# A change to a kernel

A Trainium2 kernel in raw Bass. Each change is traced through the code before it is run; then its result is given, and at the end why.

## The inputs

From the reference program:

~~~python
kernel_name = 'mk_sandwich_d1_jaxref_r2_826f98'
_drawn_inputs = setup_inputs
def setup_inputs(seed: int=0):
    np.random.seed(seed)
    _w = jnp.asarray
    def _L0_attn_setup():
        import math
        import jax, jax.numpy as jnp
        import numpy as np
        N_HEAD = 16
        STEP_DIM = 4
        def _make_mask(T):
            m = jnp.tril(jnp.ones((T, T), dtype=jnp.float32))
            cols = jnp.arange(T)
            keep_col = cols % STEP_DIM != STEP_DIM - 1
            return m * keep_col[None, :].astype(jnp.float32)
        key = jax.random.key(seed)
        ks = jax.random.split(key, 9)
        B, T, C = (2, 1024, 512)
        s = 1.0 / math.sqrt(C)
        return {'x': jax.random.normal(ks[0], (B, T, C), dtype=jnp.float32), 'Wq': jax.random.normal(ks[1], (C, C), dtype=jnp.float32) * s, 'bq': jnp.zeros((C,), dtype=jnp.float32), 'Wk': jax.random.normal(ks[2], (C, C), dtype=jnp.float32) * s, 'bk': jnp.zeros((C,), dtype=jnp.float32), 'Wv': jax.random.normal(ks[3], (C, C), dtype=jnp.float32) * s, 'bv': jnp.zeros((C,), dtype=jnp.float32), 'Wp': jax.random.normal(ks[4], (C, C), dtype=jnp.float32) * s, 'bp': jnp.zeros((C,), dtype=jnp.float32)}
    _L0_attn_in = _L0_attn_setup()
    def _L0_ffn_setup():
        import jax, jax.numpy as jnp
        import numpy as np
        NUM_OPS, B, T, D = (8, 8, 256, 512)
        key = jax.random.key(seed)
        k1, k2, k3, k4 = jax.random.split(key, 4)
        x = jax.random.normal(k1, (B, T, D), dtype=jnp.float32)
        W = jax.random.normal(k2, (NUM_OPS, D, D), dtype=jnp.float32) * 0.02
        b = jnp.zeros((NUM_OPS, D), dtype=jnp.float32)
        logits = 0.001 * jax.random.normal(k3, (NUM_OPS,), dtype=jnp.float32)
        u = jax.random.uniform(k4, (NUM_OPS,), dtype=jnp.float32, minval=1e-06, maxval=1.0 - 1e-06)
        return {'x': x, 'W': W, 'b': b, 'logits': logits, 'u': u}
    _L0_ffn_in = _L0_ffn_setup()
    _d = {'L0_attn_x': _L0_attn_in['x'], 'L0_attn_Wq': _L0_attn_in['Wq'], 'L0_attn_bq': _L0_attn_in['bq'], 'L0_attn_Wk': _L0_attn_in['Wk'], 'L0_attn_bk': _L0_attn_in['bk'], 'L0_attn_Wv': _L0_attn_in['Wv'], 'L0_attn_bv': _L0_attn_in['bv'], 'L0_attn_Wp': _L0_attn_in['Wp'], 'L0_attn_bp': _L0_attn_in['bp'], 'L0_ffn_W': _L0_ffn_in['W'], 'L0_ffn_b': _L0_ffn_in['b'], 'L0_ffn_logits': _L0_ffn_in['logits'], 'L0_ffn_u': _L0_ffn_in['u']}
    _x0 = _d['L0_attn_x']
    _d['L0_attn_x'] = jax.random.normal(jax.random.fold_in(jax.random.key(seed), 1), (4, 2048, 512), dtype=_x0.dtype)
    del _x0
    return _d
def setup_inputs(seed=0):
    import zlib
    import numpy as np
    out = dict(_drawn_inputs(seed))
    spreads = {'L0_attn_bq': (0.0, 0.1),
     'L0_attn_bk': (0.0, 0.1),
     'L0_attn_bv': (0.0, 0.1),
     'L0_attn_bp': (0.0, 0.1),
     'L0_ffn_b': (0.0, 0.1)}
    factors = {}
    for name, (base, spread) in spreads.items():
        noise = np.random.default_rng([zlib.crc32(name.encode()), seed]).standard_normal(out[name].shape)
        drawn = base * np.exp(spread * noise) if base else spread * noise
        out[name] = jnp.asarray(drawn.astype(out[name].dtype))
    for name, factor in factors.items():
        out[name] = (out[name] * factor).astype(out[name].dtype)
    return out
~~~

## The kernel

This version passes the check below. Parts that the changes do not touch are left out, as marked.

~~~python
import concourse.bass as bass
from concourse import mybir
from contextlib import ExitStack
def chunks(w):
    out, at = [], 0
    while w - at > 512:
        n = min(512, w - at - 96)
        out.append((at, n))
        at += n
    out.append((at, w - at))
    return out
def most_chunks(j):
    return max(len(chunks(384 * j + 96 * (r + 1))) for r in range(4))
def width(j, sb):
    return (512, 512, 344, 176)[max(sb - 3 * j + 1, 0)]
def p_blocks(NB, NJ):
    buf, first, before, held = {}, {}, {}, {}
# ... lines 18 to 31 left out
class Order:
    LONG = ((15, 20, 26, 27), (40, 40, 31, 35), (51, 51, 41, 42), (63, 57, 46, 58))
    AHEAD, QK, ROW, V, FINISH, EACH = 45, 25, 30, 25, 12, 6
    SWITCH = 100
    LAG = {"pe": 150, "act": 250, "dve": 220, "gp": 200, "sp": 2600, "hbm": 0}
    ENGINES = "pe", "act", "dve", "gp", "sp", "hbm"
# ... lines 38 to 54 stand in the diff
        return whole + [3 * j + 1, 3 * j + 2] * self.narrow_added(u, g)
    def sum_blocks(self, u, g):
        j = u % self.NJ
# ... lines 58 to 79 stand in the diff
        if not self.BATCH or k or u == 0:
            return [(r, r + 1) for r in range(4)]
        return [(0, 4)]
# ... lines 83 to 85 left out
        self.NJ, self.NU = NJ, NB * NJ
# ... lines 87 to 111 left out
        _, lists, self.bank, self.emptier, self.times = min(plans, key=lambda plan: plan[0])
        self.pe, self.act, self.dve, self.gp, self.sp, self.hbm = (lists[e] for e in self.ENGINES)
    def add(self, engine, rank, ns, name, needs=(), takes=()):
        self.steps[engine, *name] = (rank, ns, needs, takes)
# ... lines 116 to 124 left out
    def startup(self):
        add = self.add
# ... lines 127 to 140 left out
        for n, at in enumerate((-89, -100, -1.9, -1.85, 0.1)):
# ... lines 142 to 147 left out
        for n, at in enumerate((-87, -1.8, 0.2)):
# ... lines 149 to 153 left out
        for n, at in ((1, -60), (0, -59.5)):
# ... lines 155 to 157 left out
        for n, at in ((2, -1.5), (3, 0.3), (4, 0.4)):
            add("act", at, 2000, ("whigh", n), [("dve", "scales", 2 if n == 4 else 1)])
            add("dve", at, 2400, ("wlow", n), [("act", "whigh", n)])
        add("dve", 0.3, 500, ("fold", 0), [("hbm", "land", "b"), ("dve", "wlow", 1, 0)])
        add("pe", 0.3, 3500, ("fold",), [("dve", "fold", 0), ("act", "centre", 3), ("dve", "wlow", 0, 3)], [("psW", ("dve", "fold", 1))])
        add("dve", 0.3, 600, ("fold", 1), [("pe", "fold"), ("hbm", "land", "b")])
# ... lines 164 to 171 stand in the diff
        r0, r1 = self.batch(k, u, r)
        if r == r1 - 1:
            self.add("gp", rank, 600, ("rstd", k, u, r0), [("dve", "stats", k, u, i) for i in range(r0, r1)] + [("dve", "consts")])
        done = ("gp", "rstd", k, u, r0)
# ... lines 176 to 186 left out
    def turn(self, k, u, r, rank, after, before=()):
        add = self.add
# ... lines 189 to 193 left out
    def emptying(self, job):
        return ("dve", "join", 1 if job[0] == "p" else 3, *job[1:]) if job[0] in "pf" else ("act", "evac", job)
    def project(self, job, rank, n, ns, needs):
# ... lines 197 to 203 stand in the diff
            return
        self.add("act", rank, ns, ("evac", job), [("pe", "proj", job, 3)],
                 [("SC2", ("gp", "rest", job))] if job[0] in "qk" else [])
    def front(self, u):
        add, NJ, j = self.add, self.NJ, u % self.NJ
# ... lines 209 to 216 left out
        for mt in range(4):
            for which in "kq":
                job = (which, u, mt)
# ... lines 220 to 236 left out
    def attend(self, u):
        add, j = self.add, u % self.NJ
        last = 3 * j + 2
        for g in range(4):
# ... lines 241 to 253 left out
            add("sp", s - 0.2, 1300, ("shift", u, g), [("sp", "turn_m", u, g)]
                + [("pe", "score", u - 1, g, 3 * ((u - 1) % self.NJ) + 2, a) for a in range(4) if u])
            blocks = self.sum_blocks(u, g)
            for sb in range(last + 1):
# ... lines 258 to 276 stand in the diff
                if sb in self.added(u, g):
# ... lines 278 to 289 stand in the diff
                w = 512 if sb == "acc" else width(j, sb)
                if sb == "acc":
                    was = self.added(u, g)[-1]
# ... lines 293 to 299 stand in the diff
                before = [("pe", "sum", u, g, sb)]
            add("dve", s + 0.95, 1600, ("invert", u, g), before
# ... lines 302 to 308 left out
        if sb in self.sum_blocks(u, g):
            return "pe", "sum", u, g, sb
        return ("pe", "sum", u, g, "acc") if sb == 0 else (self.adder_on(u, g, sb, a), *self.adder(u, g, sb, a))
    def finish(self, u):
        add, s = self.add, 4 * u + 4
        for r in range(4):
            at = self.place(s, self.FINISH + self.EACH * r)
            n = 4 * u + r
# ... lines 317 to 329 stand in the diff
        left = {key: len(set(step[2])) for key, step in self.steps.items()}
        lists = {e: [] for e in self.ENGINES}
# ... lines 332 to 338 left out
        bank, emptier, held = {}, {}, [(None, None)] * self.BANKS
# ... lines 340 to 401 left out
        for key, step in self.steps.items():
# ... lines 403 to 462 left out
    def wait_ge(self, sem, value):
        if self.seen.get(sem.name, 0) < value:
            self.e.wait_ge(sem, value)
            self.seen[sem.name] = value
def sandwich_block(nc, x, Wq, Wk, Wv, bias, Wp, bp, Wf, bf, logits, uni, cf, cb, out):
    F32 = mybir.dt.float32
    F16 = mybir.dt.float16
# ... lines 470 to 474 left out
    AX = mybir.AxisListType
    RMAX = bass.bass_isa.ReduceOp.max
    NB, T, C = x.shape
    H, D = 16, 32
    NJ = T // 512
    NU = NB * NJ
    MW = 176
    T0 = (0, 168, 336)
# ... lines 483 to 486 left out
    with ctx:
        def sb(name, shape, dt):
            return ctx.enter_context(nc.sbuf_tensor(name, shape, dt))
# ... lines 490 to 493 left out
        V = sb("V", [128, 3 * NJ, 512], F32)
# ... lines 495 to 499 left out
        QKH = sb("QKH", [128, 2, 512], F16)
# ... lines 501 to 503 left out
        P = sb("P", [128, 4, 4, 512], F32)
        OTH = sb("OTH", [128, 4, 512], F16)
# ... lines 506 to 526 stand in the diff
        NHALF = sb("NHALF", [128, 4], F32)
        NM = sb("NM", [128, 2, 2, 4], F32)
        BIA = sb("BIA", [128, 3, 4], F32)
# ... lines 530 to 544 stand in the diff
        IDB = CB[:, 0:128]
        MASKM = CB[:, 128:640]
# ... lines 547 to 554 stand in the diff
            return ctx.enter_context(nc.semaphore(name))
# ... lines 556 to 563 stand in the diff
        d_w = [sem(f"d_w{n}") for n in range(5)]
        d_x = [sem(f"d_x{r}") for r in range(4)]
        d_r = [sem(f"d_r{i}") for i in range(3)]
        d_o = [sem(f"d_o{i}") for i in range(4)]
        d_qk = {w: [sem(f"d_{w}{m}") for m in range(4)] for w in "qk"}
        d_m = [sem(f"d_m{g}") for g in range(4)]
        d_h = sem("d_h")
        d_t = [sem(f"d_t{r}") for r in range(4)]
        d_f = [sem(f"d_f{i}") for i in range(2)]
        PARTS = (((0, 126, 0), (126, 2, 126)), ((0, 1, 128), (1, 126, 129), (127, 1, 255)),
# ... lines 574 to 580 stand in the diff
            for s in steps:
                name, n = signals(s)
# ... lines 583 to 586 left out
        PE = counted(order.pe, lambda s: {
            "proj": ("w", int(s[0] == "proj" and s[2] == 3)), "fold": ("w", 1), "allmax": ("x", 1), "allspread": ("x", 1), "peak": ("m", 1),
            "score": ("qk", 1), "pv": ("pv", 1), "sum": ("u", 1)}[s[0]])
        AC = counted(order.act, lambda s: ({"q": ("q", 2), "k": ("q", 1), "v": ("v", 1)}[s[1][0]] if s[0] == "evac" else
# ... lines 591 to 599 stand in the diff
            "olow": ("o", 1)}[s[0]])
        staged = max(DV[s] for s in (("wlow", 0, 3), ("wlow", 1, 3), ("wlow", 2)))
        q_job = [s[1] for s in order.act if s[0] == "high"]
        q_slot = {s: n for n, s in enumerate(q_job)}
        t_was, held = {}, {}
# ... lines 605 to 611 left out
        p_buf, p_acc, p_prev = p_blocks(NB, NJ)
        def bank(*step):
            return acc[:, order.bank[step], :]
        def emptied(engine, *step):
# ... lines 616 to 619 left out
            if step[0] == "evac":
                return {"q": a_q, "k": a_q, "v": a_v}[step[1][0]], AC[step]
# ... lines 622 to 628 stand in the diff
            return XP[:, n, :, :] if n < 2 else XF[:, n - 2, :, :].rearrange("p (l k) n -> p l (k n)", l=2)
        def yx(u, r):
            n = 4 * u + r
            return YX[:, n % 3, :] if n < 4 * NU - 1 else XR[:, 0, :]
        def resid(u, r):
            return XR[:, (4 * u + r) % 3, :] if u < NU - 1 else XB[:, r, :]
        def resid_in(u, r):
            n = 4 * u + r
            return (d_r[n % 3], 16 * (n // 3 + 1)) if u < NU - 1 else (d_x[r], 16 * (len(PARTS[r]) * NU + 1))
        def summed(u, g, sb_, a):
# ... lines 639 to 646 stand in the diff
        def turned_m(u, g):
            return d_h, 16 * (m_slot[u, g] + 1)
        def normed(k, u, r):
            step = ("norm", k, u, r)
# ... lines 651 to 667 left out
        def _(e):
# ... lines 669 to 672 left out
            for s in order.sp:
# ... lines 674 to 736 left out
                elif kind == "shift":
# ... lines 738 to 742 left out
                    for l in range(2):
                        e.dma_start(QST[96 + l:97 + l, 4 * g:4 * g + 4, :], MROW[16 * l:16 * l + 16, :]).then_inc(d_m[g], 16)
                elif kind == "turn_m":
                    u, g = s[1:]
                    n = 4 * u + g
# ... lines 748 to 754 stand in the diff
                    if u == NU - 1:
                        sp.wait_ge(g_p, GP["low", 1, u, r])
                    else:
                        sp.wait_ge(d_o[n % 3], 16 * (n // 3))
                    e.dma_start(resid(u, r), rows(x, u, r)).then_inc(resid_in(u, r)[0], 16)
# ... lines 760 to 769 left out
        def _(e):
            gp = Lean(e)
            for s in order.gp:
# ... lines 773 to 782 left out
                elif kind == "low":
# ... lines 784 to 788 left out
                    e.tensor_tensor(half[:, 1, :], src, half[:, 0, :], ALU.subtract).then_inc(g_p, 1)
                elif kind == "rest":
                    job = s[1]
                    i, n = q_slot[job] % 2, 384 if job[0] == "k" else 512
                    gp.wait_ge(a_h, AC["high", job])
# ... lines 794 to 808 stand in the diff
                    e.tensor_tensor(OTL[:, g, :], SC[:, 1, :], OTH[:, g, :], ALU.subtract).then_inc(g_o, 1)
        @block.scalar
        def _(e):
            ac = Lean(e)
            factor = None
            for s in order.act:
# ... lines 815 to 863 left out
                elif kind == "evac":
# ... lines 865 to 868 left out
                    if name in "qk":
# ... lines 870 to 873 left out
                        if which:
                            e.activation(SC[:, 2, 0:n], ps[:, 0:n], ACT.Identity, bias=BIS[:, 1, i:i + 1],
                                         scale=CO[:, 1:2]).then_inc(a_q, 1)
                        else:
                            v4 = SC[:, 2, :].rearrange("p (g f) -> p g f", f=4)
                            e.activation(v4[:, :, 0:3], ps[:, 0:384].rearrange("p (g f) -> p g f", f=3), ACT.Identity,
                                         bias=BIS[:, 0, i:i + 1], scale=CO[:, 0:1]).then_inc(a_q, 1)
                            e.activation(v4[:, :, 3:4], ps[:, 384:512].rearrange("p (g f) -> p g f", f=1), ACT.Identity,
                                         bias=BIS[:, 0, i:i + 1], scale=CO[:, 0:1]).then_inc(a_q, 1)
# ... lines 883 to 888 left out
                elif kind == "high":
                    job = s[1]
                    at, n = q_slot[job], 384 if job[0] == "k" else 512
                    ac.wait_ge(a_q, AC["evac", job])
                    if at > 1:
                        was, wu, wm = q_job[at - 2]
                        ac.wait_ge(d_qk[was][wm], 48 * (wu + 1))
                    e.activation(QKH[:, at % 2, 0:n], SC[:, 2, 0:n], ACT.Copy).then_inc(a_h, 1)
# ... lines 897 to 908 stand in the diff
                    t0 = T0[sb_ - 3 * j] if sb_ >= 3 * j else 0
                    if factor is None:
# ... lines 911 to 917 stand in the diff
                        if was[2] in order.sum_blocks(*was[:2]):
                            ac.wait_ge(p_u, PE["sum", *was])
                        elif was[2] == 0:
                            ac.wait_ge(p_u, PE["sum", *was[:2], "acc"])
# ... lines 922 to 925 left out
                    e.activation(P[:, p_buf[u, g, sb_], a, t0:512], bank(*step)[:, t0:512], ACT.Exp,
                                 scale=factor).then_inc(a_e, 1)
# ... lines 928 to 934 left out
        def _(e):
# ... lines 936 to 938 left out
            for s in order.dve:
                kind = s[0]
                if kind == "consts":
                    e.memset(ONES[:, :], 1.0).then_inc(v_c, 1)
                    e.memset(NHALF[:, :], -0.5).then_inc(v_c, 1)
# ... lines 944 to 952 stand in the diff
                    e.max(g8(3), g8(0)).then_inc(v_p, 1)
                    dv.wait_ge(v_p, at + 1)
                    e.tensor_scalar(g8(4), g8(0), G8[0:1, 3, 0:1], None, ALU.subtract, ALU.bypass).then_inc(v_p, 1)
# ... lines 956 to 965 left out
                elif kind == "stats":
                    k, u, r = s[1:]
# ... lines 968 to 975 stand in the diff
                    else:
                        dv.wait_ge(v_j, DV["join", 1, u, r])
                    at = DV[s] - 4
                    e.bn_stats(STA[:, k // 2, r, :], rows_of(k, u, r)[0]).then_inc(v_ln, 1)
                    dv.wait_ge(v_ln, at + 1)
                    e.bn_aggr(MV[:, k // 2, r, :], STA[:, k // 2, r, :]).then_inc(v_ln, 1)
# ... lines 982 to 987 stand in the diff
                    dv.wait_ge(*scaled(k, u, r))
                    e.tensor_scalar(o, i, MV[:, k // 2, r, 0:1], RR[:, k, 1, r:r + 1], ALU.subtract, ALU.mult).then_inc(v_n, 1)
                elif kind == "join":
# ... lines 991 to 996 stand in the diff
                            dv.wait_ge(d_o[0], 16 * len(range(0, 4 * NU - 4, 3)))
                        elif n > 2:
                            dv.wait_ge(v_j, DV["join", 3, *divmod(n - 3, 4)])
# ... lines 1000 to 1002 left out
                    e.scalar_tensor_tensor(out=o, in0=bank("proj", ("p" if k == 1 else "f", u, r), 0),
                                           scalar=RR[:, k, 1, r:r + 1], in1=other, op0=ALU.mult, op1=ALU.add).then_inc(v_j, 1)
# ... lines 1005 to 1010 left out
                elif kind == "peak":
# ... lines 1012 to 1015 left out
                    if ci == len(chunks(384 * j + 96 * (r + 1))) - 1:
                        dv.wait_ge(d_cb, 16)
                        ps = bank(*s)[:, 0:n]
                        e.tensor_tensor_reduce(out=ps, in0=ps, in1=MASKM[:, 512 - n:512], scale=1.0, scalar=-3.0e38,
                                               op0=ALU.add, op1=ALU.max, accum_out=maxima(u, g)[:, r, a, ci:ci + 1]
                                               ).then_inc(v_m, 1)
                        continue
                    e.tensor_reduce(maxima(u, g)[:, r, a, ci:ci + 1], bank(*s)[:, 0:n], AX.X, ALU.max).then_inc(v_m, 1)
# ... lines 1024 to 1030 stand in the diff
                        dv.wait_ge(*emptied(*order.emptier[s]))
# ... lines 1032 to 1053 stand in the diff
                    buf, acc, h = p_buf[u, g, sb_], p_acc[u, g], slice(a0, a0 + n)
                    t0 = T0[sb_ - 3 * j] if sb_ >= 3 * j else 0
                    dv.wait_ge(*made(u, g, sb_, a0, n))
                    dv.wait_ge(*made(u, g, 0, a0, n))
# ... lines 1058 to 1175 left out
                elif kind == "fold" and s[1] == 0:
                    dv.wait_ge(d_b, BIAS)
                    e.tensor_copy(BVB, BIA[:, 2, :].rearrange("p (k o) -> p k o", o=1).broadcast_to([128, 4, 128])
                                  ).then_inc(v_f, 1)
                elif kind == "fold" and s[1] == 1:
                    dv.wait_ge(p_w, PE["fold",])
                    dv.wait_ge(d_bp, 16)
# ... lines 1183 to 1191 stand in the diff
                    e.reciprocal(RC[:, c], CO[:, 3 + n:4 + n]).then_inc(v_f, 1)
# ... lines 1193 to 1214 stand in the diff
            for s in order.pe:
                kind = s[0]
                if order.emptier.get(s):
                    pe.wait_ge(*emptied(*order.emptier[s]))
                if kind == "proj":
                    job, kt = s[1:]
# ... lines 1221 to 1227 stand in the diff
                        ops = WH[:, 1, kt, c], WL[:, 1, kt, c], XTH[:, kt, 0:384], XTL[:, kt, 0:384]
                    elif name == "v":
# ... lines 1230 to 1235 left out
                    if kt == 0:
# ... lines 1237 to 1244 left out
                        else:
                            pe.wait_ge(*turned(2, u, i))
                            pe.wait_ge(v_w, DV["wlow", 4])
                    if name == "p" and u == NU - 1:
                        pe.wait_ge(g_o, GP["olow", u, kt])
# ... lines 1250 to 1259 stand in the diff
                    pe.wait_ge(d_cf, 16)
                    pe.wait_ge(v_p, max([DV["wmax", n] for n in ((0, 1), (2, 3), (4,))[s[1]]] + [DV["bmax",]]))
                    c = WMC[s[1]][2]
                    e.matmul(bank(*s)[0:c.stop - c.start, 0:128], WM[:, c], IDF, start=True, stop=True).then_inc(p_x, 1)
# ... lines 1264 to 1282 left out
                elif kind == "score":
                    u, g, sb_, a = s[1:]
                    j, h = u % NJ, 4 * g + a
                    dg = sb_ - 3 * j
                    t0 = T0[dg] if dg >= 0 else 0
                    pe.wait_ge(g_k, 1)
                    if u:
# ... lines 1290 to 1297 stand in the diff
                elif kind == "pv":
                    u, g, sb_ = s[1:]
                    j = u % NJ
                    t0 = T0[sb_ - 3 * j] if sb_ >= 3 * j else 0
                    first, last = sb_ == 0, sb_ == 3 * j + 2
# ... lines 1303 to 1310 left out
                elif kind == "sum":
                    u, g, sb_ = s[1:]
                    j = u % NJ
                    blocks = order.sum_blocks(u, g)
                    if sb_ == "acc":
                        buf, t0 = p_acc[u, g], 0
                        for a in range(4):
                            pe.wait_ge(*summed(u, g, order.added(u, g)[-1], a))
                    else:
                        buf, t0 = p_buf[u, g, sb_], T0[sb_ - 3 * j] if sb_ >= 3 * j else 0
# ... lines 1321 to 1327 left out
def kernel(**inputs):
# ... lines 1329 to 1335 left out
    def give(name, a):
        arrays[f"in_{name}_dram"] = a
        args.append(nc.dram_tensor(f"in_{name}_dram", a.shape, _mybir.dt.from_np(a.dtype), kind="ExternalInput").ap())
    bias = _np.zeros((128, 3, 4), _np.float32)
# ... lines 1340 to 1353 left out
    for i, t0 in enumerate((0, 168, 336)):
# ... lines 1355 to 1359 left out
    args.append(nc.dram_tensor("out_0_dram", shape, _mybir.dt.float32, kind="ExternalOutput").ap())
# ... lines 1361 to 1363 left out
~~~

## The check

Each version is built for the chip and then run in the instruction-level simulator with its race detector on. The run must end, and the outputs must be finite and agree with the reference within bounds. A version can fail by a data race, a semaphore race, a deadlock, NaN or inf, wrong values, a read of memory that it has not written, or a refusal by the build. The simulator fills memory that was never written with NaN and refuses most reads of bytes that still belong to an earlier tile.

## Change 1, to the kernel above

~~~diff
--- before.py
+++ after.py
@@ -38,17 +38,18 @@
     ROUNDS, WINDOWS = 6, (20000, 30000, 45000, 60000)
     BANKS = 8
     TOGETHER, PATIENCE = 2, 0
-    EXP = 0.833, 93
+    EXP = 0.833, 52
     MOST = {"psX": 2, "psW": 2, "psP": 4, "psM": 3, "psS": 4, "psO": 2, "psU": 2, "psH": 2}
-    TURNS = {"open": 1, "SC2": 1, "QKH": 2, "XP0": 1, "XP1": 1, "XTF": 2, "MHL": 2, "MROW": 1,
+    TURNS = {"open": 1, "SC2": 1, "QKH": 2, "XP0": 1, "XP1": 1, "XTF": 2, "MHL": 1, "MROW": 1,
              "XR": 3, "SC": 1}
-    MASK, NARROW, SQUARE, BATCH, QUADS = False, True, True, True, 2
-    ONPE = (0, 4, 7, 8)
-    ADDED_BY_DVE = ((2, 3), (2, 6), (3, 3), (3, 7))
+    MASKED = (False,) * 4
+    NARROW = (True,) * 4
+    BATCH, QUADS = True, 2
+    ONPE = (0, 4, 6, 7)
     def on_pe(self, u, g, sb):
         return sb >= self.ONPE[u % self.NJ]
     def narrow_added(self, u, g):
-        return self.NARROW and not (u == self.NU - 1 and g == 3)
+        return self.NARROW[u % self.NJ]
     def added(self, u, g):
         j = u % self.NJ
         whole = [s for s in range(1, 3 * j + 1) if not self.on_pe(u, g, s)]
@@ -58,22 +59,18 @@
         whole = [s for s in range(1, 3 * j + 1) if self.on_pe(u, g, s)]
         if self.narrow_added(u, g):
             return whole + ["acc"]
-        return whole + (["acc"] if j else [0]) + [3 * j + 1, 3 * j + 2]
+        return whole + (["acc"] if self.added(u, g) else [0]) + [3 * j + 1, 3 * j + 2]
     def adders(self, u, g, sb):
         j = u % self.NJ
-        if sb > 3 * j:
-            return [("dve", 0, 4)]
         if u == self.NU - 1 and g > 1:
             return [("gp", 0, 2), ("dve", 2, 2)] if g == 2 else [("dve", 0, 2), ("dve", 2, 2)]
-        if (j, sb) in self.ADDED_BY_DVE:
-            return [("dve", 0, 2), ("dve", 2, 2)]
         return [("gp", a, self.QUADS) for a in range(0, 4, self.QUADS)]
     def adder(self, u, g, sb, a):
         return [("add", u, g, sb, a0) for who, a0, n in self.adders(u, g, sb) if a0 <= a < a0 + n][0]
     def added_heads(self, u, g, sb, a):
         return [n for who, a0, n in self.adders(u, g, sb) if a0 == a][0]
-    def masked_by_dve(self, u, g, sb):
-        return self.MASK and sb >= 3 * (u % self.NJ)
+    def masked_by_dve(self, u, sb):
+        return self.MASKED[u % self.NJ] and sb >= 3 * (u % self.NJ)
     def adder_on(self, u, g, sb, a):
         return [who for who, a0, n in self.adders(u, g, sb) if a0 <= a < a0 + n][0]
     def batches(self, k, u):
@@ -164,8 +161,9 @@
         for n in range(2):
             add("dve", 0.5 + 0.2 * n, 5600, ("fold", 2, n), [("dve", "fold", 2, 0) if n else ("dve", "fold", 1), ("dve", "wlow", 3 + n), ("dve", "scales", 1 + n)])
     def moments(self, k, u, r, rank, after):
-        if k % 2 and self.SQUARE:
-            self.add("act", rank, 690, ("square", k, u, r), after)
+        if k % 2:
+            self.add("dve", rank, 620, ("bias", k, u, r), after + [("dve", "fold", 2, k // 2)])
+            self.add("act", rank, 575, ("square", k, u, r), [("dve", "bias", k, u, r)])
             self.add("dve", rank, 130, ("stats", k, u, r), [("act", "square", k, u, r)])
         else:
             self.add("dve", rank, 1060, ("stats", k, u, r), after)
@@ -197,7 +195,7 @@
         early = job[0] == "p" and job[1] == self.NU - 1
         for kt in range(4):
             before = [("pe", "proj", job, kt - 1)] if kt else needs
-            self.add("pe", rank, 3 * n / 2.4 + (220 if kt == 3 and job[0] in "pf" else 10), ("proj", job, kt),
+            self.add("pe", rank, 3 * n / 2.4 + 10, ("proj", job, kt),
                      before + [("gp", "olow", job[1], kt)] * early,
                      [] if kt else [("psP" if job[0] in "pf" else "psW", self.emptying(job))] + [("open", ("pe", "proj", job, 3))] * (not early))
         if job[0] in "pf":
@@ -258,19 +256,19 @@
                 at = s + sb / (last + 1)
                 w = width(j, sb)
                 exps = [("act", "exp", u, g, sb, a) for a in range(4)]
-                masked = sb >= 3 * j
+                masked = self.masked_by_dve(u, sb)
                 for a in range(4):
-                    add("pe", at, w / 2.4 + (85 if masked and not self.MASK else 4), ("score", u, g, sb, a),
+                    add("pe", at, w / 2.4 + (85 if sb >= 3 * j and not masked else 4), ("score", u, g, sb, a),
                         [("sp", "shift", u, g), ("sp", "kcopy")],
                         [("psS", ("act", "exp", u, g, sb, a))])
                     was = self.P_WAS.get((u, g, sb))
                     held = [("dve", "wlow", n, 3) for n in range(2)] + [("dve", "wlow", 2)]
                     if was:
                         held = [("pe", "pv", *was), self.last_use(*was, a)]
-                    add("act", at, self.EXP[0] * w + self.EXP[1], ("exp", u, g, sb, a), [("pe", "score", u, g, sb, a)] + held)
-                if masked and self.MASK:
-                    add("dve", at, 830, ("mask", u, g, sb), exps)
-                    exps = [("dve", "mask", u, g, sb)]
+                    if masked:
+                        add("dve", at, 255, ("mask", u, g, sb, a), [("pe", "score", u, g, sb, a), ("hbm", "land", "b")])
+                    add("act", at, self.EXP[0] * w + self.EXP[1], ("exp", u, g, sb, a),
+                        [("dve", "mask", u, g, sb, a) if masked else ("pe", "score", u, g, sb, a)] + held)
                 add("pe", at + 0.01, 1.75 * w + 60, ("pv", u, g, sb),
                     exps + [("pe", "pv", u, g, sb - 1)] * (sb > 0) + [("act", "evac", ("v", u, a)) for a in range(3)],
                     [] if sb else [("psO", ("dve", "out", u, g))])
@@ -278,12 +276,10 @@
                     i = self.added(u, g).index(sb)
                     for who, a0, n in self.adders(u, g, sb):
                         before = [("pe", "pv", u, g, 0)]
-                        if masked and self.MASK and not j:
-                            before.append(("dve", "mask", u, g, 0))
                         if i:
                             was = self.added(u, g)[i - 1]
                             before = [(self.adder_on(u, g, was, a), *self.adder(u, g, was, a)) for a in range(a0, a0 + n)]
-                        done = [("dve", "mask", u, g, sb)] if masked and self.MASK else [("act", "exp", u, g, sb, a) for a in range(a0, a0 + n)]
+                        done = [("act", "exp", u, g, sb, a) for a in range(a0, a0 + n)]
                         add(who, at, 142 + 2.12 * n * w if who == "gp" else 100 + 1.04 * n * w, ("add", u, g, sb, a0), done + before)
             before = []
             for sb in blocks:
@@ -293,7 +289,7 @@
                     done = [(self.adder_on(u, g, was, a), *self.adder(u, g, was, a)) for a in range(4)]
                     at = 3 * j if 3 * j + 1 in blocks else last
                 else:
-                    done = [("dve", "mask", u, g, sb)] if sb >= 3 * j and self.MASK else [("act", "exp", u, g, sb, a) for a in range(4)]
+                    done = [("act", "exp", u, g, sb, a) for a in range(4)]
                     at = sb
                 add("pe", s + at / (last + 1) + 0.02, 1.65 * w + 60, ("sum", u, g, sb), done + before,
                     [] if before else [("psU", ("dve", "invert", u, g))])
@@ -317,13 +313,13 @@
             last = u == self.NU - 1
             add("sp", at - 0.5, 650, ("load_r", u, r), [("gp", "low", 1, u, r)] if last else [("sp", "load_e")],
                 [] if last else [("XR", ("sp", "store", u, r))])
-            self.project(("p", u, r), at - 0.1, 512, 590, [("dve", "fold", 2, 1)] + [("gp", "olow", u, g) for g in range(4) if not last]
+            self.project(("p", u, r), at - 0.1, 512, 590, [("dve", "wlow", 3)] + [("gp", "olow", u, g) for g in range(4) if not last]
                          + ([("sp", "store", *divmod(n - 6, 4))] if n == 4 * self.NU - 1 else
                             [("dve", "join", 3, *divmod(n - 3, 4))] if n > 2 else []))
             self.moments(1, u, r, at, [("pe", "proj", ("p", u, r), 3)])
             self.moments(2, u, r, at, [("dve", "join", 1, u, r)])
             self.turn(2, u, r, at, [(self.normer(2, u), "norm", 2, u, r)])
-            self.project(("f", u, r), at, 512, 590, [("sp", "turn", 2, u, r), ("dve", "wlow", 4), ("dve", "fold", 2, 1)])
+            self.project(("f", u, r), at, 512, 590, [("sp", "turn", 2, u, r), ("dve", "wlow", 4)])
             self.moments(3, u, r, at, [("pe", "proj", ("f", u, r), 3)])
             add("sp", at, 650, ("store", u, r), [("dve", "join", 3, u, r)])
     def run(self):
@@ -506,21 +502,16 @@
         OTL = sb("OTL", [128, 4, 512], F16)
         YX = sb("YX", [128, 3, 512], F32)
         XR = sb("XR", [128, 3, 512], F32)
-        R3 = sb("R3", [128, 2, 512], BF16)
-        ONB = sb("ONB", [128, 128], BF16)
-        RC = sb("RC", [128, 2], F32)
-        EC = sb("EC", [128, 2], F32)
-        BM = sb("BM", [128, 2], F32)
+        BR = sb("BR", [128, 2, 512], F32)
         CM = sb("CM", [128, 2, 4], F32)
         IDF = YX[:, 1, 256:384]
         ON8 = YX[0:8, 1, 384:512]
         CB = sb("CB", [128, 128 + 512 + 3 * MW], BF16)
         ONES = sb("ONES", [128, 32], F32)
-        MP = sb("MP", [128, 2 * 16 * sum(most_chunks(j) for j in range(NJ))], F32)
-        MHL = sb("MHL", [128, 2, 128], F16)
+        MP = sb("MP", [128, 2 * 16 * sum(most_chunks(j) for j in range(1, NJ))], F32)
+        MHL = sb("MHL", [128, 128], F16)
         MROW = sb("MROW", [128, 128], F16)
         SQ = sb("SQ", [128, 2, 4], F32)
-        VOID = sb("VOID", [128, 512], BF16)
         STA = sb("STA", [128, 2, 4, 6], F32)
         MV = sb("MV", [128, 2, 4, 2], F32)
         RR = sb("RR", [128, 4, 2, 4], F32)
@@ -530,15 +521,13 @@
         BIS = sb("BIS", [128, 2, 4], F32)
         WM = sb("WM", [128, 8], F32)
         WMA = sb("WMA", [128, 8], F32)
-        WX = sb("WX", [8, 1], F32)
-        WARM = sb("WARM", [128, 1], F32)
+        TINY = sb("TINY", [128, 16], F32)
+        RC, EC, BM, EX, BD, SS = (TINY[:, c] for c in (slice(0, 2), slice(2, 4), slice(4, 6), slice(6, 8), slice(8, 11), slice(11, 14)))
+        WX, WARM = TINY[0:8, 14:15], TINY[:, 15:16]
         WD = sb("WD", [8, 8], F32)
         PW = sb("PW", [128, 8], F32)
-        BD = sb("BD", [128, 3], F32)
         SW = sb("SW", [128, 8], F32)
-        SS = sb("SS", [128, 3], F32)
         CO = sb("CO", [128, 8], F32)
-        EX = sb("EX", [128, 2], F32)
         G8 = XR[0:1, 0, 0:80].rearrange("p (k n) -> p k n", n=8)
         GI = XR[0:1, 1, 0:8].bitcast(U32)
         g8 = lambda k: G8[0:1, k, :]
@@ -547,8 +536,7 @@
         MASKT = [CB[:, 640 + MW * i:640 + MW * (i + 1)] for i in range(3)]
         stage = [P[:, 0, :, :], P[:, 1, :, :], P[:, 2, :, :], V[:, 3:7, :], V[:, 7:11, :]]
         BVB = YX[:, 2, :].rearrange("p (k n) -> p k n", k=4)
-        ROUND = YX[0:65, 1, 0:256].bitcast(BF16)
-        BP, BF = V[:, 11, :], YX[:, 0, :]
+        BP, BF = BR[:, 0, :], BR[:, 1, :]
         acc = ctx.enter_context(nc.psum_tensor("acc", [128, 8, 512], F32))
         order = Order(NB, NJ)
         def sem(name):
@@ -556,8 +544,8 @@
         p_x, p_w, p_m, p_qk, p_pv, p_u = (sem(n) for n in ("p_x", "p_w", "p_m", "p_qk", "p_pv", "p_u"))
         a_p, a_w, a_n, a_c, a_h, a_e, a_o, a_s, a_q, a_v, a_z = (
             sem(n) for n in ("a_p", "a_w", "a_n", "a_c", "a_h", "a_e", "a_o", "a_s", "a_q", "a_v", "a_z"))
-        v_p, v_c, v_w, v_f, v_ln, v_n, v_m, v_s, v_o, v_t, v_j, v_z, v_k = (
-            sem(n) for n in ("v_p", "v_c", "v_w", "v_f", "v_ln", "v_n", "v_m", "v_s", "v_o", "v_t", "v_j", "v_z", "v_k"))
+        v_p, v_c, v_w, v_f, v_ln, v_n, v_m, v_s, v_o, v_t, v_j, v_z, v_k, v_b = (
+            sem(n) for n in ("v_p", "v_c", "v_w", "v_f", "v_ln", "v_n", "v_m", "v_s", "v_o", "v_t", "v_j", "v_z", "v_k", "v_b"))
         g_k, g_ln, g_p, g_q, g_s, g_o = (sem(n) for n in ("g_k", "g_ln", "g_p", "g_q", "g_s", "g_o"))
         d_k, d_cf, d_cb, d_lg, d_lu, d_b, d_bp, d_bf = (
             sem(n) for n in ("d_k", "d_cf", "d_cb", "d_lg", "d_lu", "d_b", "d_bp", "d_bf"))
@@ -574,7 +562,7 @@
                  ((0, 2, 256), (2, 126, 258)), ((0, 128, None),))
         WMC = ((slice(0, 2), slice(2, 4), slice(0, 4)), (slice(4, 6), slice(6, 7), slice(4, 7)),
                (slice(7, 8), None, slice(7, 8)))
-        READY, FOLDED = 8, (14, 26)
+        READY, FOLDED = 6, (7, 12)
         BIAS = 16
         def counted(steps, signals):
             total, value = {}, {}
@@ -591,9 +579,9 @@
                                            {"load_b": (None, 0), "choose": ("p", 4), "whigh": ("w", 1), "exp": ("e", 1),
                                             "ohigh": ("o", 1), "square": ("s", 1), "high": ("h", 1), "cast": ("c", 1), "norm": ("n", 2), "centre": ("z", 4)}[s[0]]))
         DV = counted(order.dve, lambda s: {
-            "choose": ("p", 4 if s[-1] else 2), "consts": ("c", 8), "wmax": ("p", 1), "bmax": ("p", 3),
+            "choose": ("p", 4 if s[-1] else 2), "consts": ("c", 6), "wmax": ("p", 1), "bmax": ("p", 3),
             "allmax": ("p", 2), "scales": ("p", (16, 12, 6)[s[-1]] if s[0] == "scales" else 0), "wlow": ("w", 1),
-            "fold": ("f", 12 if s[0] == "fold" and len(s) > 2 else 1), "join": ("j", 1), "centre": ("z", 2), "stats": ("ln", 1 if s[0] == "stats" and s[1] % 2 else 4), "norm": ("n", 1),
+            "fold": ("f", 5 if s[0] == "fold" and len(s) > 2 else 1), "join": ("j", 1), "centre": ("z", 2), "stats": ("ln", 1 if s[0] == "stats" and s[1] % 2 else 4), "bias": ("b", 1), "norm": ("n", 1),
             "peak": ("m", 1), "peaks": ("m", 3), "mask": ("k", 1), "add": ("s", 1), "invert": ("o", 3), "out": ("t", 1)}[s[0]])
         GP = counted(order.gp, lambda s: {
             "kconst": ("k", 1), "rstd": ("ln", 1), "low": ("p", 1), "rest": ("q", 1), "add": ("s", 1),
@@ -622,7 +610,9 @@
             return a_e, AC[step]
         def maxima(u, g):
             n = most_chunks(u % NJ)
-            at = 32 * sum(most_chunks(j) for j in range(u % NJ)) + 16 * n * (g % 2)
+            if u % NJ == 0:
+                return maxima(u + NJ - 1, g)[:, :, :, 0:1]
+            at = 32 * sum(most_chunks(j) for j in range(1, u % NJ)) + 16 * n * (g % 2)
             return MP[:, at:at + 16 * n].rearrange("p (r a c) -> p r a c", r=4, a=4)
         def halves(k, u, r):
             n = order.half(k, u, r)
@@ -639,8 +629,6 @@
             step = order.adder(u, g, sb_, a)
             return (v_s, DV[step]) if order.adder_on(u, g, sb_, a) == "dve" else (g_s, GP[step])
         def made(u, g, sb_, a0=0, n=4):
-            if order.masked_by_dve(u, g, sb_):
-                return v_k, DV["mask", u, g, sb_]
             return a_e, max(AC["exp", u, g, sb_, a] for a in range(a0, a0 + n))
         def scaled(k, u, r):
             return g_ln, GP["rstd", k, u, order.batch(k, u, r)[0]]
@@ -748,7 +736,7 @@
                     sp.wait_ge(v_m, DV["peaks", u, g])
                     if n:
                         sp.wait_ge(d_m[(n - 1) % 4], 32 * ((n - 1) // 4 + 1))
-                    e.dma_start_transpose(MROW[:, :].rearrange("p (o n) -> p o n", o=1), MHL[:, n % 2, :]).then_inc(d_h, 16)
+                    e.dma_start_transpose(MROW[:, :].rearrange("p (o n) -> p o n", o=1), MHL[:, :]).then_inc(d_h, 16)
                 elif kind == "load_r":
                     u, r = s[1:]
                     n = 4 * u + r
@@ -794,15 +782,16 @@
                     e.tensor_tensor(QKL[:, i, 0:n], SC[:, 2, 0:n], QKH[:, i, 0:n], ALU.subtract).then_inc(g_q, 1)
                 elif kind == "add":
                     u, g, sb_, a0 = s[1:]
-                    n = order.added_heads(u, g, sb_, a0)
+                    j, n = u % NJ, order.added_heads(u, g, sb_, a0)
                     buf, acc, h = p_buf[u, g, sb_], p_acc[u, g], slice(a0, a0 + n)
+                    t0 = T0[sb_ - 3 * j] if sb_ >= 3 * j else 0
                     gp.wait_ge(*made(u, g, sb_, a0, n))
                     gp.wait_ge(p_pv, PE["pv", u, g, 0])
                     at = order.added(u, g).index(sb_)
                     if at:
                         for a in range(a0, a0 + n):
                             gp.wait_ge(*summed(u, g, order.added(u, g)[at - 1], a))
-                    e.tensor_tensor(P[:, acc, h, :], P[:, acc, h, :], P[:, buf, h, :], ALU.add).then_inc(g_s, 1)
+                    e.tensor_tensor(P[:, acc, h, t0:512], P[:, acc, h, t0:512], P[:, buf, h, t0:512], ALU.add).then_inc(g_s, 1)
                 elif kind == "olow":
                     u, g = s[1:]
                     gp.wait_ge(a_o, AC["ohigh", u, g])
@@ -897,12 +886,19 @@
                 elif kind == "square":
                     k, u, r = s[1:]
                     job = ("p" if k == 1 else "f", u, r)
-                    ac.wait_ge(p_w, PE["proj", job, 3])
+                    ac.wait_ge(v_b, DV["bias", k, u, r])
                     if u:
                         ac.wait_ge(v_ln, DV["stats", k, u - 1, r])
-                    if AC[s] > 1:
-                        ac.wait_ge(a_s, AC[s] - 1)
-                    e.activation(VOID[:, :], bank("proj", job, 0), ACT.Square, accum_out=SQ[:, k // 2, r:r + 1]).then_inc(a_s, 1)
+                    if k == 1:
+                        n = 4 * u + r
+                        if n == 4 * NU - 1:
+                            ac.wait_ge(d_o[0], 16 * len(range(0, 4 * NU - 4, 3)))
+                        elif n > 2:
+                            ac.wait_ge(v_j, DV["join", 3, *divmod(n - 3, 4)])
+                    else:
+                        ac.wait_ge(g_p, GP["low", 2, u, r])
+                    e.activation(yx(u, r) if k == 1 else resid(u, r), bank("proj", job, 0), ACT.Square, scale=512.0 ** -0.5,
+                                 accum_out=SQ[:, k // 2, r:r + 1]).then_inc(a_s, 1)
                 elif kind == "exp":
                     u, g, sb_, a = s[1:]
                     j, step = u % NJ, ("score", *s[1:])
@@ -911,7 +907,10 @@
                         ac.wait_ge(v_p, DV["scales", 0])
                         factor = e.alloc_register("factor")
                         e.reg_load(factor, EX[0:1, 1:2].bitcast(I32))
-                    ac.wait_ge(p_qk, PE[step])
+                    if order.masked_by_dve(u, sb_):
+                        ac.wait_ge(v_k, DV["mask", u, g, sb_, a])
+                    else:
+                        ac.wait_ge(p_qk, PE[step])
                     was = p_prev.get((u, g, sb_))
                     if was:
                         ac.wait_ge(p_pv, PE["pv", *was])
@@ -944,9 +943,7 @@
                     e.memset(ON8, 1.0).then_inc(v_c, 1)
                     e.memset(WM[:, :], 0.0).then_inc(v_c, 1)
                     e.memset(MP[:, :], -3.0e38).then_inc(v_c, 1)
-                    e.memset(ONB[:, :], 1.0).then_inc(v_c, 1)
-                    e.memset(R3[:, :, :], 0.0).then_inc(v_c, 1)
-                    e.memset(MHL[:, :, :], 0.0).then_inc(v_c, 1)
+                    e.memset(MHL[:, :], 0.0).then_inc(v_c, 1)
                 elif kind == "choose" and s[1] == 0:
                     at = DV[s] - 2
                     dv.wait_ge(d_lg, 16)
@@ -968,8 +965,8 @@
                     if k % 2:
                         dv.wait_ge(a_s, AC["square", k, u, r])
                         dv.wait_ge(v_f, FOLDED[k // 2])
-                        e.scalar_tensor_tensor(out=RR[:, k, 0, r:r + 1], in0=SQ[:, k // 2, r:r + 1], scalar=1.0 / 512,
-                                               in1=EC[:, k // 2:k // 2 + 1], op0=ALU.mult, op1=ALU.add).then_inc(v_ln, 1)
+                        e.tensor_scalar(RR[:, k, 0, r:r + 1], SQ[:, k // 2, r:r + 1], EC[:, k // 2:k // 2 + 1], None,
+                                        ALU.add, ALU.bypass).then_inc(v_ln, 1)
                         continue
                     if k == 0:
                         dv.wait_ge(d_x[r], 16 * len(PARTS[r]) * (u + 1))
@@ -982,6 +979,12 @@
                     dv.wait_ge(v_ln, at + 2)
                     e.tensor_scalar(RR[:, k, 0, r:r + 1], MV[:, k // 2, r, 1:2], EPS, XS ** -2, ALU.add, ALU.mult).then_inc(v_ln, 1)
                     e.tensor_scalar(NM[:, k // 2, 0, r:r + 1], MV[:, k // 2, r, 0:1], -1.0, None, ALU.mult, ALU.bypass).then_inc(v_ln, 1)
+                elif kind == "bias":
+                    k, u, r = s[1:]
+                    job = ("p" if k == 1 else "f", u, r)
+                    dv.wait_ge(p_w, PE["proj", job, 3])
+                    dv.wait_ge(v_f, FOLDED[k // 2])
+                    e.tensor_tensor(bank("proj", job, 0), bank("proj", job, 0), BR[:, k // 2, :], ALU.add).then_inc(v_b, 1)
                 elif kind == "norm":
                     k, u, r = s[1:]
                     i, o = rows_of(k, u, r)
@@ -991,6 +994,7 @@
                     k, u, r = s[1:]
                     n = 4 * u + r
                     dv.wait_ge(*scaled(k, u, r))
+                    dv.wait_ge(a_s, AC["square", k, u, r])
                     if k == 1:
                         dv.wait_ge(*resid_in(u, r))
                         if n == 4 * NU - 1:
@@ -1024,7 +1028,6 @@
                 elif kind == "peaks":
                     u, g = s[1:]
                     j, n, at = u % NJ, 4 * u + g, DV[s] - 3
-                    i = n % 2
                     dv.wait_ge(v_m, at)
                     mx = bank(*s)[:, 256:272].rearrange("p (r a) -> p r a", a=4)
                     if order.emptier[s]:
@@ -1032,22 +1035,20 @@
                     e.tensor_reduce(bank(*s)[:, 256:272],
                                     maxima(u, g).rearrange("p r a c -> p (r a) c"), AX.X, ALU.max).then_inc(v_m, 1)
                     dv.wait_ge(v_m, at + 1)
-                    if n > 1:
-                        dv.wait_ge(*turned_m(*divmod(n - 2, 4)))
-                    high, low = (MHL[:, i, 16 * l:16 * l + 16].rearrange("p (a r) -> p r a", r=4) for l in range(2))
+                    if n:
+                        dv.wait_ge(*turned_m(*divmod(n - 1, 4)))
+                    high, low = (MHL[:, 16 * l:16 * l + 16].rearrange("p (a r) -> p r a", r=4) for l in range(2))
                     e.tensor_scalar(high, mx, -1.0 / SM, None, ALU.mult, ALU.bypass).then_inc(v_m, 1)
                     dv.wait_ge(v_m, at + 2)
                     e.scalar_tensor_tensor(out=low, in0=mx, scalar=-1.0 / SM, in1=high, op0=ALU.mult, op1=ALU.subtract
                                            ).then_inc(v_m, 1)
                 elif kind == "mask":
-                    u, g, sb_ = s[1:]
-                    i = sb_ - 3 * (u % NJ)
-                    part = P[:, p_buf[u, g, sb_], :, T0[i]:T0[i] + MW]
-                    for a in range(4):
-                        dv.wait_ge(a_e, AC["exp", u, g, sb_, a])
+                    u, g, sb_, a = s[1:]
+                    step, i = ("score", *s[1:]), sb_ - 3 * (u % NJ)
+                    part = bank(*step)[:, T0[i]:T0[i] + MW]
+                    dv.wait_ge(p_qk, PE[step])
                     dv.wait_ge(d_cb, 16)
-                    e.tensor_tensor(part, part, MASKT[i].rearrange("p (o n) -> p o n", o=1).broadcast_to([128, 4, MW]),
-                                    ALU.min).then_inc(v_k, 1)
+                    e.tensor_tensor(part, part, MASKT[i], ALU.add).then_inc(v_k, 1)
                 elif kind == "add":
                     u, g, sb_, a0 = s[1:]
                     j, n = u % NJ, order.added_heads(u, g, sb_, a0)
@@ -1183,9 +1184,9 @@
                     e.tensor_tensor(BP, BP, bank("fold"), ALU.add).then_inc(v_f, 1)
                 elif kind == "fold":
                     n = s[2]
-                    at = (2, 14)[n]
+                    at = (2, 7)[n]
                     c = slice(n, n + 1)
-                    b = (BP, BF)[n][0:65, :]
+                    b = (BP, BF)[n]
                     dv.wait_ge(v_p, DV["scales", 1 + n])
                     if n:
                         dv.wait_ge(d_bf, 16)
@@ -1193,22 +1194,11 @@
                     dv.wait_ge(v_f, at + 1)
                     e.scalar_tensor_tensor(out=EC[:, c], in0=RC[:, c], scalar=EPS, in1=RC[:, c], op0=ALU.mult,
                                            op1=ALU.mult).then_inc(v_f, 1)
-                    e.tensor_reduce(BM[0:65, c], b, AX.X, ALU.add).then_inc(v_f, 1)
+                    e.tensor_reduce(BM[:, c], b, AX.X, ALU.add).then_inc(v_f, 1)
                     dv.wait_ge(v_f, at + 3)
-                    e.tensor_scalar(BM[0:65, c], BM[0:65, c], 1.0 / 512, None, ALU.mult, ALU.bypass).then_inc(v_f, 1)
+                    e.tensor_scalar(BM[:, c], BM[:, c], 1.0 / 512, None, ALU.mult, ALU.bypass).then_inc(v_f, 1)
                     dv.wait_ge(v_f, at + 4)
-                    e.tensor_scalar(b, b, BM[0:65, c], RC[0:65, c], ALU.subtract, ALU.mult).then_inc(v_f, 1)
-                    at += 5
-                    for row in (0, 32, 64):
-                        dv.wait_ge(v_f, at)
-                        e.tensor_copy(R3[row:row + 1, n, :], b[row:row + 1, :]).then_inc(v_f, 1)
-                        at += 1
-                        if row < 64:
-                            dv.wait_ge(v_f, at)
-                            e.tensor_copy(ROUND, b).then_inc(v_f, 1)
-                            dv.wait_ge(v_f, at + 1)
-                            e.tensor_tensor(b, b, ROUND, ALU.subtract).then_inc(v_f, 1)
-                            at += 2
+                    e.tensor_scalar(b, b, BM[:, c], RC[:, c], ALU.subtract, ALU.mult).then_inc(v_f, 1)
         @block.tensor
         def _(e):
             pe = Lean(e)
@@ -1221,7 +1211,6 @@
                     name, u, i = job
                     c = slice(128 * i, 128 * i + 128)
                     o = bank("proj", job, 0)[:, 0:384 if name == "k" else 512]
-                    bias = {"p": 0, "f": 1}.get(name)
                     if name == "q":
                         ops = WH[:, 0, kt, c], WL[:, 0, kt, c], XTH[:, kt, :], XTL[:, kt, :]
                     elif name == "k":
@@ -1250,10 +1239,7 @@
                     lh, ll, rh, rl = ops
                     e.matmul(o, lh, rh, start=kt == 0, stop=False)
                     e.matmul(o, ll, rh, start=False, stop=False)
-                    i = e.matmul(o, lh, rl, start=False, stop=kt == 3 and bias is None)
-                    if kt == 3 and bias is not None:
-                        pe.wait_ge(v_f, FOLDED[1])
-                        i = e.matmul(o, ONB[0:65, :], R3[0:65, bias, :], start=False, stop=True)
+                    i = e.matmul(o, lh, rl, start=False, stop=kt == 3)
                     if kt == 3:
                         i.then_inc(p_w, 1)
                 elif kind == "allmax":
@@ -1290,8 +1276,8 @@
                         pe.wait_ge(d_k, 16 * (NJ - 1))
                     pe.wait_ge(d_m[g], 32 * (u + 1))
                     i = e.matmul(bank(*s)[:, t0:512], KST[0:98, h, 128 * sb_:128 * sb_ + 128], QST[0:98, h, t0:512],
-                                 start=True, stop=dg < 0 or order.MASK)
-                    if dg >= 0 and not order.MASK:
+                                 start=True, stop=dg < 0 or order.masked_by_dve(u, sb_))
+                    if dg >= 0 and not order.masked_by_dve(u, sb_):
                         pe.wait_ge(d_cb, 16)
                         i = e.matmul(bank(*s)[:, t0:t0 + MW], IDB, MASKT[dg], start=False, stop=True)
                     i.then_inc(p_qk, 1)
~~~

### Trace

1. Hunks in order.
   - `Order` constants: `MHL` goes to 1 turn, `ONPE` becomes (0, 4, 6, 7), and `NARROW` and `MASKED` become per-j tuples. `adders` sends narrow blocks to `gp`.
   - `moments`: a DVE step `bias` comes before `square`.
   - `finish`: `project` needs `wlow` 3 or 4 in place of `fold 2,1`.
   - SBUF: `R3`, `ONB`, `VOID` and `ROUND` go; `BR` [128, 2, 512] F32 and `TINY` come; `MP` and `MHL` shrink; `BP` and `BF` move to `BR`.
   - Semaphores: `v_b` is new, `READY` is 6, `FOLDED` is (7, 12).
   - `maxima` of j = 0 aliases that of j = 3.
   - The gpsimd add slices from `t0`.
   - `square` writes `yx` or `resid` and scales by 512**-0.5.
   - `mask` becomes an unused PSUM add. `peaks` waits for `turned_m` of n-1.
   - `fold` is shortened, and the PE bias matmul is removed.

2. Counts. The `consts` memsets now are `ONES`, `NHALF`, `ON8`, `WM`, `MP`, `MHL`: six, against `("c", 6)` and `READY` 6. For `v_f`, fold 0 gives 1 and fold 1 gives 2. Fold (2,0) increments at reciprocal (3), `EC` (4), reduce (5), mean (6) and final (7). Fold (2,1) ends at 12. `at = (2, 7)[n]` and `FOLDED` agree. The final instruction reads `BM` after `at + 4` and `RC` long after `at + 1`.

3. Does the bias keep its value? Before, three bf16 parts of `(b - mean) * RC` were summed through `ONB` into the bank. Now `e.tensor_tensor(bank, bank, BR[:, k // 2, :], ALU.add)` adds the fp32 row on all 128 partitions. `BP` gets `bank("fold")`, made from `BVB` broadcast over 128 columns, so its rows are equal. `tensor_tensor(BP, BP, bank("fold"))` already read all 128 rows of `BP` in the passing code, so its load fills them. For `BF` only rows 0:65 were read before, and its load is left out; full-height loading is not shown. The names `BP` and `BF` still serve whatever loads them.
   The operands are legal: one PSUM input, one SBUF input, an fp32 PSUM output. The PSUM page of the Trainium skill allows VectorE at most one tensor input from PSUM and 4-byte writes.

4. Moments. `Square` with scale 512**-0.5 accumulates x²/512 into `SQ`. `stats` then adds `EC`, where it formerly multiplied by 1/512 first. Same number, and still one `v_ln` increment.

5. Order on the proj bank. PE finishes kt 3 (`p_w`), DVE `bias` waits for that and for `FOLDED`, ACT `square` waits `v_b`, and DVE `join` now has `dv.wait_ge(a_s, AC["square", k, u, r])`. Every pair on the bank is chained by completion semaphores, so DVE's own read after write is closed too; the Trainium skill's Vector page warns that its drain alone does not make that safe. PE refills the bank only after the emptier `join`.

6. Is `yx(u, r)` free when `square` 1 writes it? For n = 0, slot 0 no longer holds `BF`. For n = 1, slot 1 holds `IDF` and `ON8`, read by PE in `allmax` and `allspread` up to group 2. The old bias matmul waited `FOLDED[1]`, hence scales 2; now `bias` waits only `FOLDED[0]`, hence scales 1. Can allspread 2 still be reading? `scales` 2 sits on DVE as startup work, feeding `whigh` 4 at rank 0.4, while `bias` of unit 0 has rank above 4 and follows unit 0's attention. With `scales` 2 ahead of it on that in-order queue, `v_b` is raised after the wait on PE's result. The list itself is computed, not printed, so this rests on rank. For n = 2, slot 2 held `BVB`, read by the fold matmul before fold 1, which precedes count 7.
   For n = 3 and a middle n = 30, `square` waits `join 3` of n-3, the last reader of that slot. For n = 63, `yx` is `XR[:, 0, :]`, and `ac.wait_ge(d_o[0], 16 * len(range(0, 4 * NU - 4, 3)))` covers stores 0 to 57. That is the same condition as `join`, and `project` already needs store 57 there, so no cycle arises.

7. `square` 3 writes `resid(u, r)`. The last earlier use is `join` 1's input or anything up to `low` 2; `ac.wait_ge(g_p, GP["low", 2, u, r])` follows norm 2, which follows stats 2 and join 1. Proj f needs turn 2, so `low` 2 is ahead in the plan. The next load into an XR slot waits for `d_o[n % 3]`, a store after `join 3`, which waits `a_s`. In unit 15 the target is `XB[:, r, :]`, with no later load. The dropped wait `AC[s] - 1` guarded `VOID`, which is gone.

8. `MHL` with one buffer. `peaks` n writes after `turned_m` of n-1, so the transpose has read the tile. `turn_m` waits `v_m` for both halves. `TURNS["MHL"] = 1` gives the plan the same limit, so the SP and DVE lists should respect it; the line that takes the turn is left out.

9. `maxima` for j = 0. `most_chunks(0)` is 1 (at most 384 columns). u = 4 uses u = 7's region, column 0; `(r a)` still merges, with strides 4n and n. j = 3 rewrites column 0 for every r and a, since each has at least one chunk, and higher columns are untouched by j = 0. Can `peak` (4, 0) overwrite (3, 2) before its `peaks`? The distance is two groups, as between g and g + 2 inside a unit. The peak ranks are left out; where groups run in turn, `dv.wait_ge(v_m, at + 1)` completes the reading first.

10. Adds on gpsimd. For j = 0, `added` is [1, 2]. Block 1 adds P[168:512] into block 0's buffer, fully written because its t0 is 0; block 2 starts at 336. `made` waits the exps of heads a0 and a0 + 1, `p_pv` of block 0 frees the accumulator, and `summed` of block 1 orders the second add through `g_s`, which gpsimd's cores need. A middle case, j = 2: `ONPE` 6 leaves 1..5 plus 7, 8 as added, and 6 plus "acc" on PE. Last, u = 15, g = 3: added 1..6, 10, 11 on DVE in pairs, whose code already slices at `t0`. The PE sum waits for every pair of `added[-1]`. P reuse by exp goes through `sum_blocks` or "acc" in print; the add branch is partly left out.

11. `TINY`: columns 0-2, 2-4, 4-6, 6-8, 8-11, 11-14, 14, 15 are disjoint. Slicing a slice and `bitcast` already work on `XR` views. Space: `BR` 4096 and `TINY` 64 come in. `R3` 2048, `ONB` 256, `VOID` 1024, `MHL` 256, `MP` 128 and about 64 bytes of small tensors go out. That is about +384 bytes, less with padding; the total cannot be formed.

12. The masks: `MASKED` is all False, so the score matmul still adds `MASKT` with `stop` on it, and exp takes the `p_qk` branch. Removing the bias matmul moves `stop=kt == 3` to the last product, which carries `p_w`. Later waits lose nothing: bias and stats wait `v_f` themselves.

13. Weighing. No fault is established. The riskiest new access is the ACT junk write into `yx` and `resid`, closed by `ac.wait_ge(v_j, ...)`, `ac.wait_ge(g_p, ...)` and `join`'s `a_s` wait. What remains open is `BF`'s height, planner order at n = 1, the `maxima` sharing, and a few hundred bytes of SBUF. The forecast is a pass.

Verdict before the run: it passes the check (chance of passing: 75 in 100).

### Result

The version passed the check. It also gave the right result on a Trainium2 chip.

## Why change 1 passed

A near version deadlocked:

~~~text
DeadlockException: Deadlock detected!
simulate(): machine quiescent with 53 timeline(s) still parked — deadlock:
  core 0 I-12640: parked on SemWait { wait: SyncWait { sync_type: semaphore, id: 120, ant_name: Some("v_f"), wait_mode: sem_ge_imm, wait_value: Some(15), wait_reg: None }, receive_overhead_ns: 7 }
  core 0 I-1833: parked on SemWait { wait: SyncWait { sync_type: semaphore, id: 111, ant_name: Some("a_e"), wait_mode: sem_ge_imm, wait_value: Some(30), wait_reg: None }, receive_overhead_ns: 8 }
[cut]
~~~

From that version to this one:

~~~diff
--- before.py
+++ after.py
@@ -1185,5 +1185,5 @@
                 elif kind == "fold":
                     n = s[2]
-                    at = (2, 14)[n]
+                    at = (2, 7)[n]
                     c = slice(n, n + 1)
                     b = (BP, BF)[n]
~~~

The easiest place to break was the hand-numbered `v_f` ladder in `fold`. The code's rule: a wait on a semaphore raised only by this engine must name a count that the earlier increments reach.

Folds 0 and 1 raise `v_f` to 2. The shortened fold (2,0) has five increments (reciprocal, `EC`, reduce, mean, final), ending at 7. Fold (2,1) then runs 8 to 12. With `at = (2, 7)[n]` its waits are 8, 10 and 11, each matching the instruction before it, and `FOLDED` (7, 12) and `("f", 5 ...)` agree.

The near version kept `at = (2, 14)[n]`. After fold (2,1)'s reciprocal `v_f` stands at 8, yet `dv.wait_ge(v_f, at + 1)` asks for 15, above the most the program can ever raise, 12. The message shows I-12640 parked on `v_f` at 15. That wait precedes the `EC` instruction, so the in-order vector queue stops there. I-1833, parked on `a_e` at 30, is likely downstream; the message does not trace it.

In the kernel before the change 14 was right: each fold of the third kind had twelve increments, and 2 + 12 = 14.

The trace in hindsight. The forecast was right. Step 2 decided it: it counted 3 to 7, an end at 12, and found that `at = (2, 7)[n]` agrees. Step 13 named the `yx`/`resid` write as the riskiest new access instead.

Step 10 is false in "which gpsimd's cores need": the printed adds take `P[:, ...]` from partition 0, so each core rereads its own partitions, and the GPSIMD page asks for that wait only where a different core wrote.

Steps 3 (`BF` load), 6 (ranks, `allspread` reads), 7 (`low` 2 as last reader), 8 and 9 rested partly on left-out lines. The pass settles those doubts, and the SBUF space of step 11, for this build and these inputs.

To carry over. When a change shortens a chain of self-waited instructions, recount the increments and check every hand-written base (`at`), total (`FOLDED`) and per-step count against the new number, above all for the second trip, whose base depends on the first trip's length.
